# A change to a kernel

A Trainium2 kernel in raw Bass. Each change is traced through the code before it is run; then its result is given, and at the end why.

## The inputs

From the reference program:

~~~python
kernel_name = 'mk_seq_postln_d2_jaxref_r4_9a4b2d'
~~~

The reference program's inputs, by name, type and shape:

~~~text
L0_attn_x: float32 [2, 2048, 256]
L0_attn_rms1_w: float32 [256]
L0_attn_rms2_w: float32 [256]
L0_attn_in_proj_w: float32 [1024, 256]
L0_attn_conv_w: float32 [512, 4]
L0_attn_conv_b: float32 [512]
L0_attn_x_proj_w: float32 [48, 512]
L0_attn_dt_proj_w: float32 [512, 16]
L0_attn_dt_proj_b: float32 [512]
L0_attn_A_log: float32 [512, 16]
L0_attn_D_skip: float32 [512]
L0_attn_out_proj_w: float32 [256, 512]
L0_attn_fc1_w: float32 [512, 256]
L0_attn_fc1_b: float32 [512]
L0_attn_fc2_w: float32 [512, 512]
L0_attn_fc2_b: float32 [512]
L0_attn_fc3_w: float32 [256, 512]
L0_attn_fc3_b: float32 [256]
L0_ffn_Wr: float32 [256, 8]
L0_ffn_Wg: float32 [8, 256, 128]
L0_ffn_Wu: float32 [8, 256, 128]
L0_ffn_Wd: float32 [8, 128, 256]
L0_ffn_Sg: float32 [256, 256]
L0_ffn_Su: float32 [256, 256]
L0_ffn_Sd: float32 [256, 256]
L0_ffn_expert_bias: float32 [8]
L1_attn_Wq: float32 [256, 256]
L1_attn_Wk: float32 [256, 256]
L1_attn_Wv: float32 [256, 256]
L1_attn_Wo: float32 [256, 256]
L1_ffn_ln_g: float32 [256]
L1_ffn_ln_b: float32 [256]
L1_ffn_w_qkv_l: float32 [256, 1536]
L1_ffn_w_out_l: float32 [512, 256]
L1_ffn_null_q: float32 [256]
L1_ffn_rt_q: float32 [1, 256]
L1_ffn_rt_kv: float32 [1, 256]
L1_ffn_rms_g: float32 [256]
L1_ffn_w_q_h: float32 [256, 512]
L1_ffn_w_kv_h: float32 [256, 8, 128]
L1_ffn_null_kv: float32 [2, 8, 64]
L1_ffn_w_out_h: float32 [512, 256]
~~~

## The kernel

This version passes the check below. Parts that the changes do not touch are left out, as marked.

~~~python
import math
from contextlib import ExitStack
import concourse.bass as bass
from concourse import mybir
F32 = mybir.dt.float32
BF16 = mybir.dt.bfloat16
I32 = mybir.dt.int32
U32 = mybir.dt.uint32
ALU = mybir.AluOpType
ACT = mybir.ActivationFunctionType
AXX = mybir.AxisListType.X
P = 128
D = 256
DH = D // P
BATCH, SEQ = 2, 2048
TOK = BATCH * SEQ
TILES = TOK // P
GT = 4
GN = GT * P
GROUPS = TOK // GN
# ... lines 21 to 23 left out
class Steps:
    def __init__(self, eng, sem, per=0, i=0):
        self.eng, self.sem, self.base, self.per, self.n = eng, sem, i * per, per, 0
    def then(self, ins):
        self.n += 1
        ins.then_inc(self.sem, 1)
        return self.base + self.n
    def wait(self):
        self.eng.wait_ge(self.sem, self.base + self.n)
    def chain(self, ins):
        self.then(ins)
        self.wait()
# ... lines 36 to 44 left out
    def sb(self, name, shape, dt=F32):
        return self.ctx.enter_context(self.nc.sbuf_tensor(f"{self.tag}_{name}", shape, dt))
# ... lines 47 to 55 left out
def statistics(st, v, row_of, stat, mv, rstd, n):
    for j in range(n):
        st.then(v.bn_stats(stat[:, j, :], row_of(j)))
    st.wait()
# ... lines 60 to 62 left out
    st.wait()
def normalize(st, v, y, stat, mv, rstd, S, turn, i, X):
    statistics(st, v, lambda j: y[:, j, :], stat, mv, rstd, GT)
    v.tensor_scalar(mv[:, :, 1], mv[:, :, 1], LN_EPS, None, ALU.add).then_inc(S["var"], 1)
    st.eng.wait_ge(S["rstd_done"], turn)
# ... lines 68 to 70 left out
    st.wait()
def load_phase(nc, x, X, K):
    with ExitStack() as ctx:
        A = Alloc(nc, ctx, "ld")
# ... lines 75 to 78 left out
        def _(sp):
            for g in range(GROUPS):
                sp.dma_start(X[:, g * GT:(g + 1) * GT, :], xv[:, g * GT:(g + 1) * GT, :]).then_inc(x_in, 16)
            sp.wait_ge(x_in, 16 * GROUPS)
# ... lines 83 to 94 left out
def store_phase(nc, X, out):
    with ExitStack() as ctx:
        A = Alloc(nc, ctx, "st")
# ... lines 98 to 101 left out
        def _(sp):
            for g in range(GROUPS):
                sp.dma_start(ov[:, g * GT:(g + 1) * GT, :], X[:, g * GT:(g + 1) * GT, :]).then_inc(stored, 16)
            sp.wait_ge(stored, 16 * GROUPS)
DI = 2 * D
MB = DI // P
NS = 16
CONV = 4
RANK = D // 16
HID = 2 * D
HB = HID // P
# ... lines 113 to 115 left out
    st.chain(v.tensor_tensor(out=rest, in0=src, in1=dst[0:rows, :], op=ALU.subtract))
    st.then(v.tensor_copy(dst[32:32 + rows, :], rest))
    st.chain(v.tensor_copy(part, rest))
    st.chain(v.tensor_tensor(out=rest, in0=rest, in1=part, op=ALU.subtract))
# ... lines 120 to 122 left out
    st.chain(v.tensor_tensor(out=mv[:, :, 0], in0=mv[:, :, 0], in1=mv[:, :, 0], op=ALU.mult))
    st.chain(v.tensor_tensor(out=mv[:, :, 0], in0=mv[:, :, 0], in1=mv[:, :, 1], op=ALU.add))
    return v.tensor_scalar(mv[:, :, 1], mv[:, :, 0], RMS_EPS, None, ALU.add)
def mamba_phase(nc, X, K, I):
    with ExitStack() as ctx:
        A = Alloc(nc, ctx, "ma")
# ... lines 129 to 132 left out
        w_fc1, w_fc2, w_fc3 = A.sb("w_fc1", [P, DH, HID]), A.sb("w_fc2", [P, HB, HID]), A.sb("w_fc3", [P, HB, D])
        rms1, rms2 = A.sb("rms1", [P, DH]), A.sb("rms2", [P, DH])
        conv_w, conv_b = A.sb("conv_w", [P, MB, CONV]), A.sb("conv_b", [P, MB])
        dt_b, skip = A.sb("dt_b", [P, MB]), A.sb("skip", [P, MB])
# ... lines 137 to 143 stand in the diff
        ubuf = A.sb("ubuf", [P, MB, CONV - 1 + GN])
        u, gz = A.sb("u", [P, MB, GN]), A.sb("gz", [P, MB, GN])
        dt, wdt = A.sb("dt", [P, MB, GN]), A.sb("wdt", [P, MB, GN])
# ... lines 147 to 153 stand in the diff
        last = A.sb("last", [P, NS, MB])
# ... lines 155 to 161 stand in the diff
        bank = [A.ps(f"bank{k}") for k in range(2)]
        S = {n: A.sem(n) for n in (
# ... lines 164 to 170 stand in the diff
        vec = lambda a, n: a.rearrange("(m p) -> p m", p=P)
        loads = [(w_in[:, :, :], w("in_proj_w").rearrange("(h p) e -> p h e", p=P)),
# ... lines 173 to 179 left out
                 (conv_w[:, :, :], w("conv_w").rearrange("(m p) k -> p m k", p=P)), (conv_b[:, :], vec(w("conv_b"), MB)),
                 (dt_b[:, :], vec(w("dt_proj_b"), MB)), (skip[:, :], vec(w("D_skip"), MB)),
                 (a_neg[:, :, :], w("A_log").rearrange("(m p) n -> p m n", p=P)),
                 (b_fc1[:, :], vec(w("fc1_b"), HB)), (b_fc2[:, :], vec(w("fc2_b"), HB)),
# ... lines 184 to 189 stand in the diff
            with nc.allow_non_contiguous_dma(reason="vectors onto partitions, once"):
                for dst, src in loads:
# ... lines 192 to 194 left out
        def _(pool):
# ... lines 196 to 203 left out
            def powers(k, name, i):
                pool.wait_ge(S["var" + name], i + 1)
                g.tensor_tensor(out=norms[k][2][:, :], in0=norms[k][1][:, :, 1], in1=K["neghalf"][:, :], op=ALU.pow)\
                 .then_inc(S[f"rstd{name}_done"], 1)
            def body(i, tail, front):
# ... lines 209 to 224 stand in the diff
                g.tensor_tensor(out=xi, in0=xi, in1=xs[:, :, :], op=ALU.add).then_inc(S["x1_added"], 1)
            powers(0, "1", 0)
            body(FIRST, False, True)
            with pool.Fori(1, LAST) as i:
                body(i, True, True)
            body(LAST, True, False)
# ... lines 231 to 234 left out
        def _(pe):
# ... lines 236 to 238 left out
            def turn(name, i):
                pe.wait_ge(S[f"xs{name}_full"], i + 1)
                for hh in range(DH):
                    for j in range(GT):
                        m = t.transpose(bank[hh][:, j * P:(j + 1) * P], xs[:, j, hh * P:(hh + 1) * P], K["ident"][:, :])
                    m.then_inc(S["turned" + name], 1)
            def project(f):
                pe.wait_ge(S["xT1_full"], DH * (f + 1))
                for m in range(MB):
                    if m >= 2:
                        pe.wait_ge(S["u_out"], MB * f + m - 1)
                    for hh in range(DH):
# ... lines 251 to 264 stand in the diff
                    ins = t.matmul(bank[0][0:48, :], w_x[:, m, :], u[:, m, :], start=(m == 0), stop=(m == MB - 1))
                ins.then_inc(S["dbc_done"], 1)
            def project_steps(f):
                pe.wait_ge(S["dbc_out"], f + 1)
                for m in range(MB):
                    if m >= 2:
# ... lines 271 to 286 stand in the diff
                else:
                    pe.wait_ge(S["dt_abs"], MB * (i + 1))
                for m in range(MB):
                    if m >= 2:
                        pe.wait_ge(S["z_out"], MB * i + m - 1)
# ... lines 292 to 295 left out
            def hidden1(i):
                pe.wait_ge(S["xT2_full"], DH * (i + 1))
                for m in range(HB):
                    if m >= 2:
                        pe.wait_ge(S["h1_done"], HB * i + m - 1)
                    for hh in range(DH):
# ... lines 302 to 310 stand in the diff
                        ins = t.matmul(bank[m % 2][:, :], w_fc2[:, k, m * P:(m + 1) * P], h1[:, k, :],
                                       start=(k == 0), stop=(k == HB - 1))
                    ins.then_inc(S["fc2"], 1)
            def outputs(i):
                pe.wait_ge(S["h2_done"], HB * (i + 1))
                pe.wait_ge(S["x1_added"], i + 1)
                for j in range(GT):
                    out = bank[j // 2][:, (j % 2) * D:(j % 2 + 1) * D]
                    for k in range(HB):
                        t.matmul(out, h2[:, k, j * P:(j + 1) * P], w_fc3[:, k, :], start=(k == 0), stop=False)
                    t.matmul(out, one_row, b_fc3, start=False, stop=False)
                    ins = t.matmul(out, K["ident"][:, :], xg(i, j), start=False, stop=True)
# ... lines 323 to 396 stand in the diff
            a = nc.scalar
            LN_SET = "natural_log_exp_and_others"
            a.preload_act_table_set(LN_SET)
            act.wait_ge(S["w_in"], LOADED)
            a.activation(a_neg[:, :, :], a_neg[:, :, :], ACT.Exp).then_inc(S["a_exp"], 1)
            act.wait_ge(S["made"], 4 + BATCH)
            a.activation(ln_one[:, :], goes_on[:, 1:2], ACT.Ln).then_inc(S["ln_one"], 1)
            def turned(name, gain, i):
                for hh in range(DH):
                    act.wait_ge(S["turned" + name], DH * i + hh + 1)
                    a.activation(xT[:, hh, :], bank[hh][:, :], ACT.Copy, scale=gain[:, hh:hh + 1]).then_inc(S[f"xT{name}_full"], 1)
            def projected(f):
                act.wait_ge(S["halo"], f + 1)
                for m in range(MB):
                    act.wait_ge(S["u_proj"], MB * f + m + 1)
# ... lines 412 to 424 stand in the diff
                    a.activation(ex[:, m, :], bank[(m + 1) % 2][:, :], ACT.Abs, bias=dt_b[:, m:m + 1]).then_inc(S["dt_abs"], 1)
# ... lines 426 to 439 stand in the diff
                a.preload_act_table_set("silu_and_others")
                for m in range(MB):
# ... lines 442 to 496 stand in the diff
        @block.vector
# ... lines 498 to 509 stand in the diff
                    ins = v.tensor_scalar(xs[:, j, :], x_of(j), norms[k][2][:, j:j + 1], None, ALU.mult)
                ins.then_inc(S[f"xs{name}_full"], 1)
            def carry(f):
# ... lines 513 to 518 stand in the diff
                dve.wait_ge(S["dbc_out"], f + 1)
                dve.wait_ge(S["bc_ready"], f)
                split3(st, v, dbc[0:32, :], rest, part, bcp_next, 32).then_inc(S["bc_parts"], 1)
            def rests(f):
                dve.wait_ge(S["w_done"], f + 1)
                v.scalar_tensor_tensor(out=flat(ex), in0=flat(ln), scalar=1.0, in1=flat(ex), op0=ALU.subtract, op1=ALU.subtract)\
                 .then_inc(S["rest_done"], 1)
            def starts(st, i):
# ... lines 527 to 530 left out
                dve.wait_ge(S["decay_done"], NS * i)
                v.tensor_tensor(out=flat(dt), in0=flat(ramp), in1=flat(ln), op=ALU.add).then_inc(S["dt_done"], 1)
                dve.wait_ge(S["bc_parts"], i + 1)
                dve.wait_ge(S["b_spread"], NS * i)
                dve.wait_ge(S["c_spread"], NS * i)
                v.tensor_copy(bcp[:, :], bcp_next).then_inc(S["bc_ready"], 1)
                dve.wait_ge(S["dt_done"], i + 1)
                v.tensor_tensor(out=flat(wdt), in0=flat(dt), in1=flat(u), op=ALU.mult).then_inc(S["wdt_done"], 1)
                dve.wait_ge(S["wdt_done"], i + 1)
            def gate(i):
                dve.wait_ge(S["read_used"], NS * (i + 1))
                v.tensor_tensor(out=flat(gz), in0=acc[:, :], in1=flat(gz), op=ALU.mult).then_inc(S["gated"], 1)
            def variances(st, i):
                stat, mv, rstd = norms[2]
                for k in range(2):
                    dve.wait_ge(S["fc3"], 2 * i + k + 1)
                    for j in range(2 * k, 2 * k + 2):
                        st.then(v.bn_stats(stat[:, j, :], bank[k][:, (j % 2) * D:(j % 2 + 1) * D]))
                st.wait()
# ... lines 550 to 552 left out
                st.wait()
                v.tensor_scalar(mv[:, :, 1], mv[:, :, 1], LN_EPS, None, ALU.add).then_inc(S["var3"], 1)
            def finished(i):
# ... lines 556 to 560 left out
                ins.then_inc(S["x_done"], 1)
            def body(i, tail, front):
                st = Steps(dve, S["scan"], SCAN, i)
                ts = Steps(dve, S["tail"], TAIL, i - 1) if tail else None
                fs = Steps(dve, S["front"], FRONT, i + 1) if front else None
                starts(st, i)
                def drives(n):
                    dve.wait_ge(S["b_spread"], NS * i + n + 1)
                    dve.wait_ge(S["read_done"], NS * i + max(n - 2, 0))
                    v.tensor_tensor(out=state[n % 3][:, :, :], in0=wdt[:, :, :], in1=each(spread_b[:, :], MB),
                                    op=ALU.mult).then_inc(S["drive_done"], 1)
                def scans(n):
                    dve.wait_ge(S["decay_done"], NS * i + n + 1)
                    dve.wait_ge(S["drive_done"], NS * i + n + 1)
                    st.wait()
                    for m in range(MB):
                        ins = v.tensor_tensor_scan(state[n % 3][:, m, :], decay[n % 2][:, m, :], state[n % 3][:, m, :],
                                                   last[:, n, m:m + 1], ALU.mult, ALU.add)
                    ins.then_inc(S["scan_done"], 1)
                def keeps(n):
                    dve.wait_ge(S["scan_done"], NS * i + n + 1)
                    st.then(v.tensor_scalar(last[:, n, :], state[n % 3][:, :, GN - 1], goes_on[:, bass.ds(i + 1, 1)], None, ALU.mult))
                drives(0)
                for n in range(NS):
                    if n + 1 < NS:
                        drives(n + 1)
                    if n >= 1:
                        keeps(n - 1)
# ... lines 589 to 612 stand in the diff
                    if s:
                        s.close()
            dve.wait_ge(S["a_exp"], 1)
            dve.wait_ge(S["ln_one"], 1)
# ... lines 617 to 629 stand in the diff
            body(FIRST, False, True)
            with dve.Fori(1, LAST) as i:
                body(i, True, True)
            body(LAST, True, False)
            ts = Steps(dve, S["tail"], TAIL, LAST)
            gate(LAST)
            dve.wait_ge(S["x1_full"], 2 * GROUPS)
# ... lines 637 to 641 left out
E = 8
# ... lines 643 to 645 left out
def moe_phase(nc, X, K, Wr, Wg, Wu, Wd, Sg, Su, Sd, expert_bias):
    with ExitStack() as ctx:
        A = Alloc(nc, ctx, "moe")
        wr, wg, wu = A.sb("wr", [P, DH, E]), A.sb("wg", [P, DH, UNITS * P]), A.sb("wu", [P, DH, UNITS * P])
        wd, ebias = A.sb("wd", [P, UNITS, D]), A.sb("ebias", [P, E])
        xg, xT = A.sb("xg", [P, GT, D]), A.sb("xT", [P, DH, GN])
# ... lines 652 to 657 left out
        rest, part = A.sb("rest", [E, GN]), A.sb("part", [E, GN], BF16)
        y, stat, mv, rstd = A.sb("y", [P, GT, D]), A.sb("stat", [P, GT, 6]), A.sb("mv", [P, GT, 2]), A.sb("rstd", [P, GT])
        turn = [A.ps(f"turn{n}") for n in range(DH)]
        gate, up = [A.ps(f"gate{n}") for n in range(2)], [A.ps(f"up{n}") for n in range(2)]
        lg, spread = A.ps("lg"), A.ps("spread")
        sems = ("w_in", "ready", "xg_full", "turned", "xT_full", "logits", "dve", "gap", "halves", "weights",
                "rwT_turned", "gated", "upped", "silued", "spreaded", "h_done", "out_done", "var", "rstd_done", "y_done", "tanh")
        S = {n: A.sem(n) for n in sems}
# ... lines 666 to 684 left out
        def _(pool):
# ... lines 686 to 688 left out
            with pool.Fori(0, GROUPS) as i:
                pool.wait_ge(S["y_done"], 2 * i)
                nc.gpsimd.tensor_copy(xg[:, :, :], X[:, bass.ds(i * GT, GT), :]).then_inc(S["xg_full"], 1)
# ... lines 692 to 695 left out
        def _(pe):
            pe.wait_ge(S["w_in"], 16 * W_DMAS)
            with pe.Fori(0, GROUPS) as i:
# ... lines 699 to 702 left out
                        t = nc.tensor.transpose(turn[hh][:, j * P:(j + 1) * P], xg[:, j, hh * P:(hh + 1) * P], K["ident"][:, :])
# ... lines 704 to 710 left out
                for n, u in enumerate(order):
# ... lines 712 to 716 left out
                    m.then_inc(S["gated"], 1)
# ... lines 718 to 722 left out
                    m.then_inc(S["gated"], 1)
# ... lines 724 to 726 left out
                            t = nc.tensor.transpose(spread[0:E, j * P:(j + 1) * P], rw[:, j, :], K["ident"][:, :])
                        t.then_inc(S["rwT_turned"], 1)
                        pe.wait_ge(S["halves"], i + 1)
                    if n >= 2:
                        if n >= 3:
                            pe.wait_ge(S["h_done"], E * i + n - 2)
                        nc.tensor.matmul(spread[:, :], K["sel"][:, u:u + 1].to_broadcast([96, P]), rwp[:, :], start=True,
                                         stop=True).then_inc(S["spreaded"], 1)
                pe.wait_ge(S["h_done"], E * (i + 1))
# ... lines 736 to 742 left out
        def _(act):
            with act.Fori(0, GROUPS) as i:
                for hh in range(DH):
                    act.wait_ge(S["turned"], DH * i + hh + 1)
                    nc.scalar.activation(xT[:, hh, :], turn[hh][:, :], ACT.Copy).then_inc(S["xT_full"], 1)
                for n in range(UNITS):
                    act.wait_ge(S["gated"], 2 * UNITS * i + 2 * n + 1)
                    if n >= 2:
                        act.wait_ge(S["upped"], UNITS * i + n - 1)
                    nc.scalar.activation(silu[:, n % 2, :], gate[n % 2][:, :], ACT.Silu).then_inc(S["silued"], 1)
                    if n == 0:
                        act.wait_ge(S["gap"], i + 1)
                        nc.scalar.activation(th[:, :], km[:, :], ACT.Tanh, scale=0.5).then_inc(S["tanh"], 1)
        @block.vector
        def _(dve):
# ... lines 758 to 760 left out
            with dve.Fori(0, GROUPS) as i:
# ... lines 762 to 782 left out
                def unit(n):
                    u = order[n]
                    dve.wait_ge(S["silued"], UNITS * i + n + 1)
                    dve.wait_ge(S["gated"], 2 * UNITS * i + 2 * n + 2)
# ... lines 787 to 808 left out
HW = 512
HT = HW // P
# ... lines 811 to 813 left out
def banded_phase(nc, X, K, tag, W, heads, scale, shift, valid, norm=None, add=None):
    rows = HW // heads
# ... lines 816 to 820 left out
    with ExitStack() as ctx:
        A = Alloc(nc, ctx, tag)
        wq, wk, wv = (A.sb(n, [P, DH, HW]) for n in ("wq", "wk", "wv"))
        wo = A.sb("wo", [P, HT, D])
        gain, bias = A.sb("gain", [P, DH]), A.sb("bias", [P, DH])
# ... lines 826 to 839 left out
        mixed = A.sb("mixed", [P, HT, P])
# ... lines 841 to 844 left out
        bank = [A.ps(f"bank{k}") for k in range(8)]
        score, turned, outT, small = bank[0:3], bank[3:5], bank[5:7], bank[7]
        S = {n: A.sem(n) for n in (
            "w_in", "made", "zeroed", "xs_full", "turned", "xT_full", "proj", "proj_out", "v_done", "v_out", "halo", "var", "rstd_done", "dve",
            "q_copied", "k_copied", "masked", "scored", "maxed", "exped", "prob_turned", "probT_full", "outT_done", "inv_done",
            "inv_turned", "invT_full", "spread", "invs_full", "mixed_full", "out_done", "y_done", "x_done", "picks", "picked0", "picked1", "chunk_pv", "started")}
# ... lines 851 to 1020 left out
        def _(act):
# ... lines 1022 to 1024 left out
            with act.Fori(0, BATCH) as b:
# ... lines 1026 to 1045 left out
                with act.Fori(0, CHUNKS // 2) as c2:
# ... lines 1047 to 1052 left out
                    for k in range(2):
# ... lines 1054 to 1056 left out
                        for p in range(pairs):
# ... lines 1058 to 1062 left out
                            for a in range(2):
                                h = head(p, a)
                                ins = a_.activation(prob[p % 3][:, a, :], score[p % 3][:, a * KEYS:(a + 1) * KEYS], ACT.Exp,
                                                    bias=nmax[:, h:h + 1], accum_out=sums[:, h:h + 1])
# ... lines 1067 to 1135 left out
                        v.tensor_scalar(xc, y[:, :], mv[:, 0, 0:1], rstd[:, 0:1], ALU.subtract, ALU.mult).then_inc(S["x_done"], 1)
# ... lines 1137 to 1155 left out
LH, DHD = 8, 64
# ... lines 1157 to 1161 left out
PROBLEMS = 2 * BATCH
ROUTES = ((0, QT_), (1, QT_), (2, KVT), (3, KVT))
RANKED = BATCH * (QT_ + KVT)
# ... lines 1165 to 1168 left out
def route_block(nc, X, K, I, R):
    T = BT
    with ExitStack() as ctx:
        A = Alloc(nc, ctx, "ro")
        rt, prod = A.sb("rt", [P, 2, D]), A.sb("prod", [P, GT, D])
        s, d, ex = A.sb("s", [P, PROBLEMS, T]), A.sb("d", [P, PROBLEMS, T]), A.sb("ex", [P, PROBLEMS, T])
        part, na, m, mk, lnt = (A.sb(n, [P, PROBLEMS]) for n in ("part", "na", "m", "mk", "lnt"))
        top, diag = A.sb("top", [PROBLEMS, 1]), A.sb("diag", [PROBLEMS, PROBLEMS])
        logk, first = A.sb("logk", [P, PROBLEMS]), A.sb("first", [P, PROBLEMS])
        ones, before = A.sb("ones", [P, P]), A.sb("before", [P, P])
# ... lines 1179 to 1186 left out
        lt, eq, sel, incl, rank = (A.sb(n, [P, PROBLEMS, T]) for n in ("lt", "eq", "sel", "incl", "rank"))
# ... lines 1188 to 1191 left out
        rows = A.sb("rows", [P, RANKED], U32)
        small, totals, tri, tot = (A.ps(n) for n in ("small", "totals", "tri", "tot"))
        acc = [A.ps(f"acc{k}") for k in range(KVT)]
        S = {n: A.sem(n) for n in ("loaded", "spilled", "made", "dve", "maxed", "max_turned", "max_diag", "max_spread", "shifted", "exped",
                                   "summed", "totalled", "logged", "low", "scored", "counted", "tallied", "flagged", "placed", "ties",
                                   "chosen", "vals_full", "hot_full", "hot_used", "listed", "rows_full", "gathered")}
# ... lines 1198 to 1314 left out
            v.tensor_scalar(diag[:, :], K["ident"][0:PROBLEMS, 0:PROBLEMS], top[:, 0:1], None, ALU.mult).then_inc(S["max_diag"], 1)
# ... lines 1316 to 1403 left out
def heavy_block(nc, X, K, I, R):
    w = lambda n: I["L1_ffn_" + n]
    RT = QT_ + KVT
    with ExitStack() as ctx:
        A = Alloc(nc, ctx, "he")
# ... lines 1409 to 1421 left out
        invs, mixed = A.sb("invs", [P, HT, P]), A.sb("mixed", [P, HT, P])
        y = [A.sb(f"y{k}", [P, D]) for k in range(QT_)]
        bank = [A.ps(f"bank{k}") for k in range(8)]
        score, turned, outT, nullT, small = bank[0:3], bank[3:5], bank[5], bank[6], bank[7]
        S = {n: A.sem(n) for n in (
            "w_in", "zeroed", "made", "dve", "var", "rstd_done", "xs_full", "turned", "xT_full", "q_done", "q_out", "k_done", "k_out", "v_done",
            "v_out", "null_scored", "null_out", "scored", "maxed", "exped", "prob_turned", "probT_full", "outT_done", "null_shift",
            "null_exped", "inv_done", "nprob_turned", "nprobT_full", "inv_turned", "invT_full", "null_mixed", "invs_used", "spread", "invs_full",
            "mixed_full", "out_done", "y_full", "stored")}
# ... lines 1431 to 1561 left out
        def _(act):
            a_ = nc.scalar
            act.wait_ge(S["w_in"], LOADED)
            with act.Fori(0, BATCH) as b:
# ... lines 1566 to 1570 left out
                for n in range(2):
                    act.wait_ge(S["q_done"], 2 * b + n + 1)
                    a_.activation(Q[:, 2 * n:2 * n + 2, :], bank[3 + n][:, :].rearrange("p (m q) -> p m q", m=2), ACT.Copy,
                                  scale=DHD ** -0.5).then_inc(S["q_out"], 1)
# ... lines 1575 to 1680 left out
        K = {"ident": ctx.enter_context(nc.sbuf_tensor("ident", [P, P], F32)),
             "neghalf": ctx.enter_context(nc.sbuf_tensor("neghalf", [P, GT], F32))}
        with nc.sbuf_tensor("sel", [96, 32], BF16) as K["sel"]:
# ... lines 1684 to 1708 left out
~~~

## The check

Each version is built for the chip and then run in the instruction-level simulator with its race detector on. The run must end, and the outputs must be finite and agree with the reference within bounds. A version can fail by a data race, a semaphore race, a deadlock, NaN or inf, wrong values, a read of memory that it has not written, or a refusal by the build. The simulator fills memory that was never written with NaN and refuses most reads of bytes that still belong to an earlier tile. The race detector takes semaphore waits and drains, with what follows from them, as order. Queue order serves between TensorE's matmuls and transposes, except in the row-tile case below; on another engine it does not order a compute instruction's write after an earlier compute instruction's read, whatever the distance. It also counts as data races, when nothing orders them, two engines on one PSUM bank and 32-partition quadrant, reads included; two matmuls from different row tiles of one tiling mode into one bank and quadrant; and two Pool instructions in which different Q7 cores both read or both write the same 16 partitions, the cores being counted from each operand's start partition. A wait on an engine's compute instruction covers its earlier compute instructions. Most reads of SBUF or PSUM bytes last written under another tensor's name are refused, padding included.

## Change 1, to the kernel above

~~~diff
--- before.py
+++ after.py
@@ -137,7 +137,7 @@
         a_neg = A.sb("a_neg", [P, MB, NS])
         b_fc1, b_fc2 = A.sb("b_fc1", [P, HB]), A.sb("b_fc2", [P, HB])
         b_fc3, one_row = w_dt[0:1, 0:D], w_dt[0:1, D:D + P]
-        diag_conv, diag_skip = A.sb("diag_conv", [P, MB, CONV, P]), A.sb("diag_skip", [P, MB, P])
+        diag_skip = A.sb("diag_skip", [P, MB, P])
         goes_on = A.sb("goes_on", [P, GROUPS + 1])
         ln_one = A.sb("ln_one", [P, 1])
         xs, xT = A.sb("xs", [P, GT, D]), A.sb("xT", [P, DH, GN])
@@ -147,7 +147,7 @@
         bcp = A.sb("bcp", [96, GN], BF16)
         ramp = A.sb("ramp", [P, MB, GN])
         h1, h2 = A.sb("h1", [P, HB, GN]), A.sb("h2", [P, HB, GN])
-        decay = [A.sb(f"decay{k}", [P, MB, GN]) for k in range(2)]
+        decay = [A.sb(f"decay{k}", [P, MB, GN]) for k in range(3)]
         state = [A.sb(f"state{k}", [P, MB, GN]) for k in range(3)]
         read = [A.sb(f"read{k}", [P, MB, GN]) for k in range(2)]
         cs = [A.sb(f"cs{k}", [P, GN]) for k in range(2)]
@@ -155,7 +155,8 @@
         norms = [(A.sb(f"stat{k}", [P, GT, 6]), A.sb(f"mv{k}", [P, GT, 2]), A.sb(f"rstd{k}", [P, GT])) for k in range(3)]
         dbc, bcp_next = xs[0:48, 0:2, :].rearrange("p j d -> p (j d)"), xs[0:96, 2, :].bitcast(BF16)
         ex, ln = h1, h2
-        rest, part = ln[0:32, 0, :], ln[0:32, 1, 0:GN // 2].bitcast(BF16)
+        rest, part = ex[0:32, 0, :], ex[0:32, 1, 0:GN // 2].bitcast(BF16)
+        conv = ramp
         acc = A.ps("acc", (P, MB * GN))
         accs = lambda m: acc[:, m * GN:(m + 1) * GN]
         spread_b, spread_c = A.ps("spread_b"), A.ps("spread_c")
@@ -164,7 +165,7 @@
             "w_in", "a_exp", "ln_one", "a_neg", "made", "diags", "front", "scan", "tail",
             "var1", "rstd1_done", "xs1_full", "turned1", "xT1_full", "halo", "u_proj", "u_out", "conv_done", "u_full", "dbc_done", "dbc_out",
             "bc_parts", "dt_raw", "ramp_out", "dt_abs", "ex_done", "w_done", "rest_done", "log_done",
-            "dt_done", "wdt_done", "bc_ready", "b_spread", "c_spread", "decay_done", "c_copied", "drive_done", "scan_done", "read_done", "read_used",
+            "dt_done", "wdt_done", "bc_ready", "b_spread", "c_spread", "decay_done", "c_copied", "drive_done", "scan_done", "read_done", "joined", "read_used",
             "gated", "mixed", "x1_full", "x1_added", "z_proj", "z_out", "var2", "rstd2_done", "xs2_full", "turned2", "xT2_full",
             "fc1", "h1_done", "fc2", "h2_done", "fc3", "var3", "rstd3_done", "x_done")}
         block = ctx.enter_context(nc.Block())
@@ -184,6 +185,8 @@
                  (b_fc3, w("fc3_b").unsqueeze(0))]
         LOADED = 16 * len(loads)
         FIRST, LAST = 0, GROUPS - 1
+        JOINED = [n for n in range(NS) if n % 4 == 3]
+        SUMS = [n for n in range(NS) if n + 1 not in JOINED]
         xg = lambda i, j: X[:, bass.ds(i * GT + j, 1), :].rearrange("p a d -> p (a d)")
         @block.sync
         def _(sp):
@@ -209,16 +212,26 @@
                 for n in range(NS):
                     pool.wait_ge(S["scan_done"], NS * i + n + 1)
                     pool.wait_ge(S["c_copied"], NS * i + n + 1)
-                    pool.wait_ge(S["read_used"], NS * i + n - 1) if n >= 2 else None
+                    if n - 2 in SUMS:
+                        pool.wait_ge(S["read_used"], len(SUMS) * i + SUMS.index(n - 2) + 1)
+                    elif n >= 2:
+                        pool.wait_ge(S["joined"], len(JOINED) * i + JOINED.index(n - 1) + 1)
+                    else:
+                        pool.wait_ge(S["read_used"], len(SUMS) * i)
+                        pool.wait_ge(S["joined"], len(JOINED) * i)
                     g.tensor_tensor(out=read[n % 2][:, :, :], in0=state[n % 3][:, :, :], in1=each(cs[n % 2][:, :], MB),
                                     op=ALU.mult).then_inc(S["read_done"], 1)
-                    if tail and n == 2:
+                    if n in JOINED:
+                        pool.wait_ge(S["read_done"], NS * i + n + 1)
+                        g.tensor_tensor(out=read[n % 2][:, :, :], in0=read[n % 2][:, :, :], in1=read[(n - 1) % 2][:, :, :],
+                                        op=ALU.add).then_inc(S["joined"], 1)
+                    if tail and n == 3:
                         adds(i - 1)
                         powers(1, "2", i - 1)
-                    if tail and n == 7:
+                    if front and n == 5:
+                        powers(0, "1", i + 1)
+                    if tail and n == 14:
                         powers(2, "3", i - 1)
-                    if front and n == 8:
-                        powers(0, "1", i + 1)
             def adds(i):
                 pool.wait_ge(S["x1_full"], 2 * (i + 1))
                 xi = X[:, bass.ds(i * GT, GT), :]
@@ -251,14 +264,6 @@
                         ins = t.matmul(bank[m % 2][:, :], w_in[:, hh, m * P:(m + 1) * P], xT[:, hh, :],
                                        start=(hh == 0), stop=(hh == DH - 1))
                     ins.then_inc(S["u_proj"], 1)
-            def convolve(f):
-                pe.wait_ge(S["u_out"], MB * (f + 1))
-                for m in range(MB):
-                    if m >= 2:
-                        pe.wait_ge(S["u_full"], MB * f + m - 1)
-                    for k in range(CONV):
-                        ins = t.matmul(bank[m % 2][:, :], diag_conv[:, m, k, :], ubuf[:, m, k:k + GN], start=(k == 0), stop=(k == CONV - 1))
-                    ins.then_inc(S["conv_done"], 1)
             def project_rows(f):
                 pe.wait_ge(S["u_full"], MB * (f + 1))
                 for m in range(MB):
@@ -271,16 +276,13 @@
                         pe.wait_ge(S["dt_abs"], MB * f + m - 1)
                     t.matmul(bank[(m + 1) % 2][:, :], w_dt[32:48, m * P:(m + 1) * P], dbc[32:48, :], start=True, stop=True,
                              tile_position=(32, 0)).then_inc(S["dt_raw"], 1)
-            def mix(i):
-                pe.wait_ge(S["gated"], i + 1)
-                pe.wait_ge(S["dt_abs"], MB * (i + 1) + MB) if i is not LAST else None
-                for j in range(GT):
-                    out = bank[j // 2][:, (j % 2) * D:(j % 2 + 1) * D]
+            def mix(i, k):
+                for j in range(2 * k, 2 * k + 2):
+                    out = bank[k][:, (j % 2) * D:(j % 2 + 1) * D]
                     for m in range(MB):
                         t.matmul(out, gz[:, m, j * P:(j + 1) * P], w_out[:, m, :], start=(m == 0), stop=False)
                     ins = t.matmul(out, K["ident"][:, :], xg(i, j), start=False, stop=True)
-                    if j % 2:
-                        ins.then_inc(S["mixed"], 1)
+                ins.then_inc(S["mixed"], 1)
             def gates(i, tail):
                 if tail:
                     pe.wait_ge(S["x1_full"], 2 * i)
@@ -302,9 +304,9 @@
                         ins = t.matmul(bank[m % 2][:, :], w_fc1[:, hh, m * P:(m + 1) * P], xT[:, hh, :],
                                        start=(hh == 0), stop=(hh == DH - 1))
                     ins.then_inc(S["fc1"], 1)
-            def hidden2(i):
+            def hidden2(i, ms):
                 pe.wait_ge(S["h1_done"], HB * (i + 1))
-                for m in range(HB):
+                for m in ms:
                     if m >= 2:
                         pe.wait_ge(S["h2_done"], HB * i + m - 1)
                     for k in range(HB):
@@ -323,74 +325,81 @@
                     if j % 2:
                         ins.then_inc(S["fc3"], 1)
             def body(i, tail, front):
-                def spread(n):
+                def spread(n, rows, bank_, free, name):
                     if n >= 1:
-                        pe.wait_ge(S["drive_done"], NS * i + n)
-                    t.matmul(spread_b[:, :], K["sel"][:, n:n + 1].to_broadcast([96, P]), bcp[:, :], start=True, stop=True)\
-                     .then_inc(S["b_spread"], 1)
-                    if n >= 1:
-                        pe.wait_ge(S["c_copied"], NS * i + n)
-                    t.matmul(spread_c[:, :], K["sel"][:, NS + n:NS + n + 1].to_broadcast([96, P]), bcp[:, :], start=True, stop=True)\
-                     .then_inc(S["c_spread"], 1)
+                        pe.wait_ge(S[free], NS * i + n)
+                    t.matmul(bank_[:, :], K["sel"][:, rows + n:rows + n + 1].to_broadcast([96, P]), bcp[:, :], start=True, stop=True)\
+                     .then_inc(S[name], 1)
                 def sum_states(n):
-                    pe.wait_ge(S["read_done"], NS * i + n + 1)
+                    if n in JOINED:
+                        pe.wait_ge(S["joined"], len(JOINED) * i + JOINED.index(n) + 1)
+                    else:
+                        pe.wait_ge(S["read_done"], NS * i + n + 1)
                     for m in range(MB):
                         ins = t.matmul(accs(m), K["ident"][:, :], read[n % 2][:, m, :], start=False, stop=(n == NS - 1))
                     ins.then_inc(S["read_used"], 1)
                 pe.wait_ge(S["bc_ready"], i + 1)
-                spread(0)
+                spread(0, 0, spread_b, "drive_done", "b_spread")
+                spread(0, NS, spread_c, "c_copied", "c_spread")
                 for n in range(NS):
                     if n + 1 < NS:
-                        spread(n + 1)
+                        spread(n + 1, 0, spread_b, "drive_done", "b_spread")
+                    if n - 2 in SUMS:
+                        sum_states(n - 2)
+                    if n + 1 < NS:
+                        spread(n + 1, NS, spread_c, "c_copied", "c_spread")
                     if n == 1:
-                        pe.wait_ge(S["gated"], i) if tail else pe.wait_ge(S["diags"], MB * (CONV + 1))
+                        pe.wait_ge(S["gated"], i) if tail else pe.wait_ge(S["diags"], MB)
                         for m in range(MB):
                             t.matmul(accs(m), diag_skip[:, m, :], u[:, m, :], start=True, stop=False)
-                    if n >= 2:
-                        sum_states(n - 2)
                     if tail and n == 1:
-                        mix(i - 1)
-                    if n == 2:
+                        pe.wait_ge(S["x_done"], i - 1)
+                        pe.wait_ge(S["dt_abs"], MB * (i + 1))
+                        mix(i - 1, 0)
+                    if tail and n == 2:
+                        mix(i - 1, 1)
+                    if n == 3:
                         gates(i, tail)
-                    if tail and n == 4:
+                    if tail and n == 5:
                         pe.wait_ge(S["z_out"], MB * (i + 1))
                         turn("2", i - 1)
-                    if tail and n == 5:
+                    if tail and n == 6:
                         hidden1(i - 1)
-                    if tail and n == 6:
-                        hidden2(i - 1)
-                    if tail and n == 7:
+                    if front and n == 7:
+                        pe.wait_ge(S["h1_done"], HB * i) if tail else pe.wait_ge(S["z_out"], MB * (i + 1))
+                        turn("1", i + 1)
+                    if front and n == 8:
+                        project(i + 1)
+                    if tail and n == 9:
+                        pe.wait_ge(S["u_out"], MB * (i + 2)) if front else None
+                        hidden2(i - 1, range(2))
+                    if tail and n == 10:
+                        hidden2(i - 1, range(2, HB))
+                    if front and n == 11:
+                        pe.wait_ge(S["h2_done"], HB * i) if tail else None
+                        project_rows(i + 1)
+                    if front and n == 12:
+                        project_steps(i + 1)
+                    if tail and n == 13:
+                        pe.wait_ge(S["dt_abs"], MB * (i + 2)) if front else None
                         outputs(i - 1)
-                    if front and n == 9:
-                        pe.wait_ge(S["x_done"], i) if tail else pe.wait_ge(S["z_out"], MB * (i + 1))
-                        turn("1", i + 1)
-                    if front and n == 10:
-                        project(i + 1)
-                    if front and n == 11:
-                        convolve(i + 1)
-                    if front and n == 12:
-                        project_rows(i + 1)
-                    if front and n == 13:
-                        project_steps(i + 1)
-                sum_states(NS - 2)
                 sum_states(NS - 1)
             turn("1", 0)
             project(0)
-            pe.wait_ge(S["diags"], MB * (CONV + 1))
-            convolve(0)
             project_rows(0)
             project_steps(0)
             body(FIRST, False, True)
             with pe.Fori(1, LAST) as i:
                 body(i, True, True)
             body(LAST, True, False)
+            pe.wait_ge(S["gated"], GROUPS)
             pe.wait_ge(S["x_done"], LAST)
-            mix(LAST)
-            turn_after = LAST
-            pe.wait_ge(S["x1_full"], 2 * (turn_after + 1))
+            mix(LAST, 0)
+            mix(LAST, 1)
+            pe.wait_ge(S["x1_full"], 2 * GROUPS)
             turn("2", LAST)
             hidden1(LAST)
-            hidden2(LAST)
+            hidden2(LAST, range(HB))
             outputs(LAST)
         @block.scalar
         def _(act):
@@ -412,13 +421,13 @@
                     a.activation(ubuf[:, m, CONV - 1:], bank[m % 2][:, :], ACT.Copy).then_inc(S["u_out"], 1)
             def convolved(f):
                 a.preload_act_table_set("silu_and_others")
-                act.wait_ge(S["wdt_done"], f)
                 for m in range(MB):
                     act.wait_ge(S["conv_done"], MB * f + m + 1)
-                    a.activation(u[:, m, :], bank[m % 2][:, :], ACT.Silu, bias=conv_b[:, m:m + 1]).then_inc(S["u_full"], 1)
+                    a.activation(u[:, m, :], conv[:, m, :], ACT.Silu).then_inc(S["u_full"], 1)
                 a.preload_act_table_set(LN_SET)
             def steps_raw(f):
-                act.wait_ge(S["dt_done"], f)
+                act.wait_ge(S["bc_parts"], f + 1)
+                act.wait_ge(S["u_full"], MB * (f + 1))
                 for m in range(MB):
                     act.wait_ge(S["dt_raw"], MB * f + m + 1)
                     a.activation(ramp[:, m, :], bank[(m + 1) % 2][:, :], ACT.Relu, bias=dt_b[:, m:m + 1]).then_inc(S["ramp_out"], 1)
@@ -426,14 +435,14 @@
             def steps_exp(f):
                 act.wait_ge(S["dt_abs"], MB * (f + 1))
                 a.activation(ex[:, :, :], ex[:, :, :], ACT.Exp, scale=-1.0).then_inc(S["ex_done"], 1)
+            def steps_one(f, tail):
+                act.wait_ge(S["fc3"], 2 * (f - 1)) if tail else None
                 act.wait_ge(S["ex_done"], f + 1)
-                act.wait_ge(S["bc_parts"], f + 1)
                 a.activation(ln[:, :, :], ex[:, :, :], ACT.Identity, bias=1.0).then_inc(S["w_done"], 1)
             def steps_log(f):
                 act.wait_ge(S["rest_done"], f + 1)
                 a.activation(ln[:, :, :], ln[:, :, :], ACT.Ln).then_inc(S["log_done"], 1)
-            def mixed(i):
-                for k in range(2):
+            def mixed(i, k):
                     act.wait_ge(S["mixed"], 2 * i + k + 1)
                     a.activation(xs[:, 2 * k:2 * k + 2, :], bank[k][:, :].rearrange("p (j d) -> p j d", d=D), ACT.Copy).then_inc(S["x1_full"], 1)
             def gates(i):
@@ -442,55 +451,66 @@
                     act.wait_ge(S["z_proj"], MB * i + m + 1)
                     a.activation(gz[:, m, :], bank[m % 2][:, :], ACT.Silu).then_inc(S["z_out"], 1)
                 a.preload_act_table_set(LN_SET)
-            def hidden(i, done, h, h_done, bias):
-                for m in range(HB):
+            def hidden(i, done, h, h_done, bias, ms=range(HB)):
+                for m in ms:
                     act.wait_ge(S[done], HB * i + m + 1)
                     a.activation(h[:, m, :], bank[m % 2][:, :], ACT.Relu, bias=bias[:, m:m + 1]).then_inc(S[h_done], 1)
             def body(i, tail, front):
+                def decays(n):
+                    act.wait_ge(S["scan_done"], NS * i + max(n - 2, 0))
+                    for m in range(MB):
+                        ins = a.activation(decay[n % 3][:, m, :], dt[:, m, :], ACT.Exp, scale=a_neg[:, m, n:n + 1])
+                    ins.then_inc(S["decay_done"], 1)
                 act.wait_ge(S["dt_done"], i + 1)
+                decays(0)
+                decays(1)
                 for n in range(NS):
-                    if n >= 2:
-                        act.wait_ge(S["scan_done"], NS * i + n - 1)
-                    for m in range(MB):
-                        ins = a.activation(decay[n % 2][:, m, :], dt[:, m, :], ACT.Exp, scale=a_neg[:, m, n:n + 1])
-                    ins.then_inc(S["decay_done"], 1)
+                    if n + 2 < NS:
+                        decays(n + 2)
                     act.wait_ge(S["c_spread"], NS * i + n + 1)
                     if n >= 2:
                         act.wait_ge(S["read_done"], NS * i + n - 1)
                     a.activation(cs[n % 2][:, :], spread_c[:, :], ACT.Copy).then_inc(S["c_copied"], 1)
-                    if tail and n == 1:
-                        mixed(i - 1)
-                    if n == 2:
+                    if tail and n in (1, 2):
+                        mixed(i - 1, n - 1)
+                    if n == 3:
                         gates(i)
-                    if tail and n == 4:
+                    if tail and n == 5:
                         turned("2", rms2, i - 1)
-                    if tail and n == 5:
+                    if tail and n == 6:
                         hidden(i - 1, "fc1", h1, "h1_done", b_fc1)
-                    if tail and n == 6:
-                        hidden(i - 1, "fc2", h2, "h2_done", b_fc2)
-                    if front and n == 9:
+                    if front and n == 7:
                         turned("1", rms1, i + 1)
+                    if front and n == 8:
+                        projected(i + 1)
+                    if tail and n == 9:
+                        hidden(i - 1, "fc2", h2, "h2_done", b_fc2, range(2))
+                    if tail and n == 10:
+                        hidden(i - 1, "fc2", h2, "h2_done", b_fc2, range(2, HB))
                     if front and n == 10:
-                        projected(i + 1)
-                    if front and n == 11:
                         convolved(i + 1)
+                    if front and n == 12:
+                        steps_raw(i + 1)
                     if front and n == 13:
-                        steps_raw(i + 1)
                         steps_exp(i + 1)
                     if front and n == 14:
+                        steps_one(i + 1, tail)
+                    if front and n == 15:
                         steps_log(i + 1)
             turned("1", rms1, 0)
             projected(0)
             convolved(0)
             steps_raw(0)
             steps_exp(0)
+            steps_one(0, False)
             steps_log(0)
             act.wait_ge(S["a_neg"], 1)
             body(FIRST, False, True)
             with act.Fori(1, LAST) as i:
                 body(i, True, True)
             body(LAST, True, False)
-            mixed(LAST)
+            mixed(LAST, 0)
+            mixed(LAST, 1)
             turned("2", rms2, LAST)
             hidden(LAST, "fc1", h1, "h1_done", b_fc1)
             hidden(LAST, "fc2", h2, "h2_done", b_fc2)
@@ -498,12 +518,14 @@
         def _(dve):
             v = nc.vector
             flat = lambda a: a[:, :, :].rearrange("p m t -> p (m t)")
-            FRONT, SCAN, TAIL = 16, NS + 1, 20
+            FRONT, SCAN, TAIL = 16 + MB * (CONV - 1), NS + 1, 20
             def norm(st, k, name, i, x_of):
                 stat, mv, rstd = norms[k]
                 mean_square(st, v, x_of, stat, mv, rstd).then_inc(S["var" + name], 1)
             def scaled(k, name, i, x_of):
                 dve.wait_ge(S[f"rstd{name}_done"], i + 1)
+                if name == "1":
+                    dve.wait_ge(S["turned2"], DH * (i - 1)) if i is not 0 else None
                 if name == "2":
                     dve.wait_ge(S["x1_added"], i + 1)
                 for j in range(GT):
@@ -513,6 +535,17 @@
                 dve.wait_ge(S["conv_done"], MB * f)
                 v.tensor_scalar(ubuf[:, :, 0:CONV - 1], ubuf[:, :, GN:GN + CONV - 1], goes_on[:, bass.ds(f, 1)], None,
                                 ALU.mult).then_inc(S["halo"], 1)
+            def convolve(st, f, ms):
+                for m in ms:
+                    dve.wait_ge(S["u_out"], MB * f + m + 1)
+                    st.then(v.tensor_scalar(conv[:, m, :], ubuf[:, m, CONV - 1:], conv_w[:, m, CONV - 1:CONV], conv_b[:, m:m + 1],
+                                            ALU.mult, ALU.add))
+                for k in range(CONV - 1):
+                    st.wait()
+                    for m in ms:
+                        ins = v.scalar_tensor_tensor(out=conv[:, m, :], in0=ubuf[:, m, k:k + GN], scalar=conv_w[:, m, k:k + 1],
+                                                     in1=conv[:, m, :], op0=ALU.mult, op1=ALU.add)
+                        st.then(ins) if k < CONV - 2 else ins.then_inc(S["conv_done"], 1)
             def parts(st, f):
                 dve.wait_ge(S["dbc_done"], f + 1)
                 v.tensor_copy(dbc, bank[0][0:48, :]).then_inc(S["dbc_out"], 1)
@@ -589,24 +622,28 @@
                     scans(n)
                     if tail and n == 0:
                         gate(i - 1)
-                    if tail and n == 2:
+                    if front and n == 1:
+                        carry(i + 1)
+                    if tail and n == 3:
                         dve.wait_ge(S["x1_full"], 2 * i)
                         norm(ts, 1, "2", i - 1, lambda j: xs[:, j, :])
-                    if tail and n == 3:
+                    if tail and n == 4:
                         scaled(1, "2", i - 1, lambda j: xs[:, j, :])
-                    if tail and n == 7:
+                    if front and n == 5:
+                        norm(fs, 0, "1", i + 1, lambda j: xg(i + 1, j))
+                    if front and n == 6:
+                        scaled(0, "1", i + 1, lambda j: xg(i + 1, j))
+                    if front and n == 8:
+                        convolve(fs, i + 1, range(2))
+                    if front and n == 9:
+                        convolve(fs, i + 1, range(2, MB))
+                    if front and n == 11:
+                        parts(fs, i + 1)
+                    if tail and n == 14:
                         variances(ts, i - 1)
-                    if tail and n == 8:
+                    if tail and n == 15:
                         finished(i - 1)
-                    if front and n == 1:
-                        carry(i + 1)
-                    if front and n == 8:
-                        norm(fs, 0, "1", i + 1, lambda j: xg(i + 1, j))
-                    if front and n == 9:
-                        scaled(0, "1", i + 1, lambda j: xg(i + 1, j))
-                    if front and n == 12:
-                        parts(fs, i + 1)
-                    if front and n == 14:
+                    if front and n == 15:
                         rests(i + 1)
                 keeps(NS - 1)
                 for s in (st, ts, fs):
@@ -617,13 +654,13 @@
             v.tensor_scalar(a_neg[:, :, :], a_neg[:, :, :], -1.0, None, ALU.mult).then_inc(S["a_neg"], 1)
             dve.wait_ge(S["made"], 4 + BATCH)
             for m in range(MB):
-                for k in range(CONV):
-                    v.tensor_scalar(diag_conv[:, m, k, :], K["ident"][:, :], conv_w[:, m, k:k + 1], None, ALU.mult).then_inc(S["diags"], 1)
                 v.tensor_scalar(diag_skip[:, m, :], K["ident"][:, :], skip[:, m:m + 1], None, ALU.mult).then_inc(S["diags"], 1)
             fs = Steps(dve, S["front"], FRONT, 0)
             carry(0)
             norm(fs, 0, "1", 0, lambda j: xg(0, j))
             scaled(0, "1", 0, lambda j: xg(0, j))
+            convolve(fs, 0, range(2))
+            convolve(fs, 0, range(2, MB))
             parts(fs, 0)
             rests(0)
             fs.close()
~~~

### Trace

1. The hunks in order.
 - Buffers: `diag_conv` goes and `decay` grows from 2 to 3. `rest, part` move from `ln` (h2) to `ex` (h1), and `conv = ramp` is a new alias.
 - Semaphores: `joined` is added, with the lists `JOINED` and `SUMS`.
 - Pool: the `read` waits are rewritten. For n in JOINED, an add folds read[(n-1)%2] into read[n%2]. The helper steps move to n = 3, 5, 14.
 - PE: `convolve` is removed, `mix` and `hidden2` are split, `spread` is parameterised, `sum_states` waits on `joined` or `read_done`, and the schedule is reordered.
 - Act: `convolved` reads `conv` and loses its `wdt_done` wait. `steps_raw` changes its waits, `steps_one` is split off, and decays run two ahead.
 - DVE: FRONT rises, `scaled` gains a `turned2` wait, and `convolve` is done by tensor_scalar and scalar_tensor_tensor. The schedule moves, and the `diags` count drops to MB.

2. Space. `diag_conv` held 4·4·128·4 = 8192 bytes per partition. The third decay takes 4·512·4 = 8192 bytes. The totals are equal.

3. Do the step counts on `front` agree? In one `convolve` call with two m values, the first pass gives 2 steps, k = 0 and k = 1 give 4, and k = 2 goes to `conv_done`. That is 6 per call and 12 for both calls, and `MB * (CONV - 1)` = 4·3 = 12. FRONT = 28 agrees. `conv_done` receives 4 per f, matching `MB * f + m + 1` on Act and `MB * f` in `carry`.

4. Does the convolution itself hold? Tap 3 times `conv_w[:, m, 3:4]` plus `conv_b` comes first, then taps 0 to 2 are added, each after `st.wait()`. The halo columns are written by `carry`. `projected` waits for `halo` before it increments `u_out`, and `convolve` waits for `u_out`, so the read of columns 0:3 is ordered. All operands are fp32 SBUF with [P, 1] scalars, which VectorE accepts.

5. Is `conv` over `ramp` safe? The last reader of ramp is `in0=flat(ramp)` in `starts`, on DVE. DVE then executes `dve.wait_ge(S["dt_done"], i + 1)`, long before n = 8. Act overwrites ramp in `steps_raw` only after `act.wait_ge(S["u_full"], MB * (f + 1))`, which covers its own reads of conv.

6. Can `convolved` overwrite u while it is still read, now that the `wdt_done` wait has gone? DVE passed `wdt_done` at i+1 before it issued the convolution, so `conv_done` carries that order. The PE skip matmuls at n = 1 precede `u_proj` of f = i+1, which Act waited for at n = 8. The u bytes are free.

7. rest and part in `ex`. `parts` follows `dbc_done`. PE issues `project_rows` only after `pe.wait_ge(S["h2_done"], HB * i) if tail`, so every h1 read of `hidden2` is over. Act's Abs into ex waits for `bc_parts` at f+1. These hunks agree with each other.

8. Decay slots. `decays(n)` overwrites the slot of n-3. It waits for scan_done ≥ 16i + n-2, which is the completion of scan n-3. At the start of a body it waits for 16i, the whole previous body.

9. The read slots. JOINED = [3, 7, 11, 15]. SUMS = [0, 1, 3, 4, 5, 7, 8, 9, 11, 12, 13, 15], length 12. On Pool, n = 2 waits for read_used 12i+1 (sum 0), and n = 3 for 12i+2. For n = 4, the value 2 is not in SUMS, so it waits for joined 4i+1, the add that consumed read[0]. At n = 5 it waits for 12i+3 (sum 3). The add waits for its own `read_done` 16i+n+1, which orders the products across the Q7 cores. PE runs `sum_states` for 0, 1, 3 and so on to 13, and then for 15 after the loop. The slots are consistent.

10. So `read_used` now rises by 12 per body instead of 16, because `ins.then_inc(S["read_used"], 1)` runs once per `sum_states` call. Who else waits on it? `gate`, a printed line outside every hunk, still reads `dve.wait_ge(S["read_used"], NS * (i + 1))`. Its threshold is 16(i+1).

11. First trips. Body 0 has tail False, so no gate runs, and it ends with read_used = 12. In body 1, DVE issues drives(0), then at n = 0 drives(1) and scans(0), then `gate(i - 1)` = gate(0), which waits for read_used ≥ 16. Only 12 have been given, so four more must come from body 1 on PE.

12. Can PE supply them? In body 1, PE does spread(0) for b and c. At n = 0 it does spread(1), and 0-2 is not in SUMS. At n = 1 it does spread(2) on drive_done 16+2, which drives(1) gives, and -1 is not in SUMS. Then comes `pe.wait_ge(S["gated"], i) if tail`, which needs gated ≥ 1. The first `sum_states` of this body, n-2 = 0, comes at n = 2, behind that wait. `gated` is incremented only by the multiply in `gate`, behind DVE's wait for 16. PE waits for gated while DVE waits for read_used, and neither can move.

13. Does another increment exist? The changed Pool waits use `len(SUMS) * i`, which confirms 12 per body as the intended count. A hidden increment of four would make those waits pass early. PE's queue is the only printed source. MATMULs complete in program order by the Trainium skill's TensorE page, so no later sum can run ahead of the blocked wait.

14. Does the run reach body 1 cleanly?
 - Prologue: PE turn, project; Act projected; DVE convolve(0); Act convolved; PE project_rows; DVE parts; Act steps_raw, steps_exp, steps_one; DVE rests; Act steps_log. No cycle appears.
 - Prologue waits: in `scaled`, `i is not 0` is false for 0, so no wait is emitted. For f = 1 it waits for turned2 ≥ 0.
 - Body 0: banks 0 and 1 pass from gates (z_out) to turn "1" at n = 7, then xT1_full, project, u_full, project_rows, dbc_out, project_steps. Each write follows the other engine's read.
 - DVE rests and Act steps_log at n = 15 follow steps_one at n = 14, in order.

15. Remaining places, briefly. `mix(i - 1, 0)` waits for x_done and dt_abs, and the `gated` wait ahead of it in the same n covers gz. After the loop, `pe.wait_ge(S["gated"], GROUPS)` suits a gate that could fire. No other printed line waits on `read_used`.

16. Forecast. The one fault found is certain on every schedule: gate(0) needs 16 counts where 12 exist, and PE cannot add any before gated rises. No race or unwritten read was found in the printed prologue and body 0. The kernel should stop in body 1 as a deadlock.

Verdict before the run: it deadlocks (chance of passing: 3 in 100).

### Result

The version failed with a data race.

~~~text
RaceCondition: Single-core race (core 0)
READ(ma_decay0) without proper synchronization with prior op WRITE(ma_decay0) which is Activation instruction #56, but this READ is only synchronized with Activation instructions through #53.
Prior Instruction I-1464 : ACT Activation wait:S[ma_scan_done]>=4 out=[dt.float32@ma_decay0_set:[[2048, 128], [1, 512]]] in=[dt.float32@ma_dt_set:[[2048, 128], [1, 512]], 0, dt.float32@ma_a_neg_set+6:[[64, 128], [1, 1]], 0] func=ActivationFunctionType.Exp 
Current Instruction I-2222 : DVE TensorScalarPtr wait:S[ma_scan]>=5 out=[dt.float32@ma_state1_set:[[2048, 128], [1, 512]]] in=[dt.float32@ma_decay0_set:[[2048, 128], [1, 512]], dt.float32@ma_last_set+16:[[64, 128], [1, 1]], dt.float32@ma_state1_set:[[2048, 128], [1, 512]]] op0=AluOpType.mult reverse0=False op1=AluOpType.add reverse1=False apply_transpose=False is_tensor_scalar_addr=False is_scalar_tensor_tensor=True is_tensor_tensor_scan=True negate_second_output=False 
~~~

## Trying a fix

The read is I-2222 on DVE: `ma_last_set+16` with MB = 4 and `ma_state1` give n = 4, so `scans(4)` reads `decay[4 % 2]`, slot 0. The prior write is Act's I-1464, instruction #56: its `scan_done>=4` is `max(n - 2, 0)` at n = 6, so `decays(6)` fills slot 6 % 3 = 0. The change moved Act to `decay[n % 3]` but left DVE's scan on `n % 2`; `decays(4)` fills slot 1. DVE's wait for five decays covers Act only through #53. The reader must use modulo 3; shrinking the ring would undo the run-ahead. Steps 10 to 12 rightly found a second leftover: `gate` asks for 16 `read_used` counts per body where SUMS gives 12, so it needs `len(SUMS)`.

~~~diff
--- before.py
+++ after.py
@@ -572,5 +572,5 @@
                 dve.wait_ge(S["wdt_done"], i + 1)
             def gate(i):
-                dve.wait_ge(S["read_used"], NS * (i + 1))
+                dve.wait_ge(S["read_used"], len(SUMS) * (i + 1))
                 v.tensor_tensor(out=flat(gz), in0=acc[:, :], in1=flat(gz), op=ALU.mult).then_inc(S["gated"], 1)
             def variances(st, i):
@@ -608,5 +608,5 @@
                     st.wait()
                     for m in range(MB):
-                        ins = v.tensor_tensor_scan(state[n % 3][:, m, :], decay[n % 2][:, m, :], state[n % 3][:, m, :],
+                        ins = v.tensor_tensor_scan(state[n % 3][:, m, :], decay[n % 3][:, m, :], state[n % 3][:, m, :],
                                                    last[:, n, m:m + 1], ALU.mult, ALU.add)
                     ins.then_inc(S["scan_done"], 1)
~~~

With modulo 3 on both sides, `scans(n)` reads what `decays(n)` wrote, and `decays(n + 3)` waits for that scan's `scan_done`. `gate` now passes when all 12 sums of its body are complete, and the next body's sums stand behind `gated`. Neither edit takes space or adds an increment. The remaining risk is a later fault in the moved schedule, which the early race would have hidden; the printed waits show none, though left-out lines remain. Chance of passing: 85 in 100.

The patched version passed the check.

The pass confirms that the two edits together suffice; it does not test the `gate` edit alone, and the patched version was not run on a chip. The patch cures the fault and gives up no part of the change. One reading in the cause is false: `decay_done` ≥ 5 ends at `decays(4)`, Act's #45. #53 is the second `z_out`, which PE waits for in `gates` before it issues the b spread that `drives(5)` waits for.

## Why change 1 failed

The rule is in the stated check: semaphore waits and what follows from them count as order. The waits were written for writer and reader on one slot: `scan_done` frees a slot for its next decay, and `decay_done` hands it to the scan. With two slots on both sides, as before the change, they were enough.

`gate` falls under a second rule: a wait for a running count needs the increments that a body really gives.

A chip would be harmed. The Trainium skill's overview calls unsynced concurrent access a real hazard. Even without overlap, scan 2 reads slot 0 while decay 2 lies in slot 2, so the values are wrong (not run).

The trace in hindsight. Step 8 went wrong. It computed when `decays(n)` may overwrite "the slot of n-3", and assumed without checking that the scan reads that same slot. The reader, `v.tensor_tensor_scan(state[n % 3][:, m, :], decay[n % 2][:, m, :], ...`, is printed outside the diff and was never quoted. Step 14 then checked body 0 without pairing decay writers and readers, and step 16 reported that no race was found there.

The second fault, in steps 10 to 12, holds by arithmetic. No run reached it, since the race stopped the first one in body 0, and the patched version mends it with `len(SUMS) * (i + 1)`. Step 16's forecast of a stop in body 1 was wrong, because the race comes in body 0.

Step 15's remark that no other printed line waits on `read_used` is also false as worded: Pool's waits in step 9 do.

To carry over. When a ring of buffers changes depth, list every line that indexes it, readers outside the diff included, and compare writer and reader slots at the first n where the old and new moduli differ. Do the same for every wait on a semaphore whose count per trip changes.
